# A change to a kernel

A Trainium2 kernel in Tile. Each change is traced through the code before it is run; then its result is given, and at the end why.

## The inputs

From the reference program:

~~~python
kernel_name = 'mk_conv_attn_hybrid_d2_conv_nhwc256_362c03'
~~~

The reference program's inputs, by name, type and shape:

~~~text
x: float32 [1, 64, 64, 256]
L0_conv_W1: float32 [256, 256, 1, 1]
L0_conv_W3: float32 [256, 256, 3, 3]
L0_conv_W5: float32 [256, 256, 5, 5]
L0_conv_Wdw: float32 [768, 1, 3, 3]
L0_conv_Wproj: float32 [256, 256, 1, 1]
L0_conv_temperature: float32 [8, 1, 1]
L1_attn_in_proj_w: float32 [2, 1024, 256]
L1_attn_conv_w: float32 [2, 512, 4]
L1_attn_conv_b: float32 [2, 512]
L1_attn_x_proj_w: float32 [2, 48, 512]
L1_attn_dt_proj_w: float32 [2, 512, 16]
L1_attn_dt_proj_b: float32 [2, 512]
L1_attn_A_log: float32 [2, 512, 16]
L1_attn_Dp: float32 [2, 512]
L1_attn_out_proj_w: float32 [2, 256, 512]
L1_attn_ln_g: float32 [256]
L1_attn_ln_b: float32 [256]
L1_attn_w1: float32 [512, 256]
L1_attn_b1: float32 [512]
L1_attn_w2: float32 [256, 512]
L1_attn_b2: float32 [256]
L1_ffn_Wr: float32 [256, 8]
L1_ffn_br: float32 [8]
L1_ffn_W1: float32 [8, 256, 512]
L1_ffn_b1: float32 [8, 512]
L1_ffn_W2: float32 [8, 512, 256]
L1_ffn_b2: float32 [8, 256]
L1_ffn_gamma: float32 [256]
L1_ffn_beta: float32 [256]
~~~

## The kernel

This version passes the check below. Parts that the changes do not touch are left out, as marked.

~~~python
from contextlib import ExitStack
import concourse.bass as bass
import concourse.tile as tile
from concourse import mybir
from concourse._compat import with_exitstack
from concourse.masks import make_identity
FP = mybir.dt.float32
BF = mybir.dt.bfloat16
I32 = mybir.dt.int32
U32 = mybir.dt.uint32
AF = mybir.ActivationFunctionType
ALU = mybir.AluOpType
# ... lines 13 to 15 left out
P = 128
# ... lines 17 to 19 left out
CT = C // P
N = 512
NCH = NT // N
NB = NT // P
ROWS = N // W
NE = 8
# ... lines 26 to 28 left out
ET = DI // P
DS = 16
# ... lines 31 to 47 left out
    for _ in range(n):
# ... lines 49 to 54 left out
class Ctx:
    def __init__(self, tc, pool, rows, small):
        nc = self.nc = tc.nc
        self.rows = rows
# ... lines 59 to 61 left out
        self.ident = pool.tile([P, P], FP, name="ident")
# ... lines 63 to 74 left out
def layer_norm(cx, pool, new_psum, src, dst, mul=None, rest=0, centred=False, halves=False):
    nc = cx.nc
    xc = src
    def summed(x):
        if halves:
            both = pool.tile([P, N], FP, name="ln_both", tag="ln_rstd", bufs=1)
            nc.vector.tensor_tensor(both, x[:, 0, :], x[:, 1, :], ALU.add)
            yield "PE"
        ps = new_psum()
        if halves:
            nc.tensor.matmul(ps, cx.mean_mat, both, start=True, stop=True)
        else:
            for t in range(CT):
                nc.tensor.matmul(ps, cx.mean_mat, x[:, t, :], start=t == 0, stop=t == CT - 1)
        return ps
    if not centred:
        ps = yield from summed(src)
        yield "DVE"
        xc = pool.tile([P, CT, N], FP, name="ln_xc", tag="ln_xc", bufs=1)
        nc.vector.tensor_tensor(xc, src, ps[:, None, :].to_broadcast([P, CT, N]), ALU.subtract)
    yield "ACT"
    nc.scalar.activation(dst, xc, AF.Square)
    yield "PE"
    ps = yield from summed(dst)
    yield "ACT"
    rstd = pool.tile([P, N], FP, name="ln_rstd", tag="ln_rstd", bufs=1)
    nc.scalar.activation(rstd[0:1, :], ps[0:1, :], AF.Identity, bias=cx.eps[0:1, :])
    row = cx.rows.tile([1, N], FP, name="ln_row", tag="ln_row", bufs=2)
    nc.sync.dma_start(out=row, in_=rstd[0:1, :])
    few = pool.tile([P, N // P], FP, name="ln_few", tag="ln_few", bufs=1)
    nc.sync.dma_start(out=few, in_=row.rearrange("o (p j) -> (o p) j", p=P))
    for at in range(1 + rest):
        yield "POOL" if at == rest else "DMA"
    nc.gpsimd.tensor_tensor(few, few, cx.minus_half, ALU.pow)
    inv = cx.rows.tile([1, N], FP, name="ln_inv", tag="ln_inv", bufs=2)
    nc.sync.dma_start(out=inv.rearrange("o (p j) -> (o p) j", p=P), in_=few)
    nc.sync.dma_start(out=rstd, in_=inv.to_broadcast([P, N]))
    for at in range(1 + rest):
        yield "POOL" if at == rest else "DMA"
    (mul or nc.vector).tensor_tensor(dst, xc, rstd[:, None, :].to_broadcast([P, CT, N]), ALU.mult)
    yield "ACT"
def deviations(cx, few, ps, sq, cols=range(N // P)):
    nc, at = cx.nc, slice(cols[0], cols[-1] + 1)
# ... lines 118 to 124 left out
def spread(cx, ps, diag, few, cols=range(N // P)):
# ... lines 126 to 129 left out
    at = slice(P * cols[0], P * cols[-1] + P)
    cx.nc.tensor.matmul(ps[:, at], cx.mean_mat, diag[:, at], start=True, stop=True)
def conv_phase(cx, xT, w1, w3, w5, temp, qd, kd, vd, uk, uv):
    nc, tc = cx.nc, cx.tc
    HR = 32
    LAG = 24
    TX = W // 4
    with ExitStack() as ctx:
        one = ctx.enter_context(tc.tile_pool(name="a_one", bufs=1))
# ... lines 139 to 143 left out
        pms = ctx.enter_context(tc.tile_pool(name="a_pms", bufs=1, space=PSUM))
# ... lines 145 to 192 left out
            y = tp.tile([P, 4, 32], FP, name="py", tag="t")
            nc.vector.tensor_tensor(y, x, first_of[:, None, :].to_broadcast([P, 4, 32]), ALU.mult)
            ps = pms.tile([P, N], FP, name="ps", tag=f"ps{t}")
# ... lines 196 to 215 left out
        def weights(kind, co, dy, r):
# ... lines 217 to 233 left out
            for i in (3, 5) if kind == "v" else (3,):
                o, store = pair(i)
                w_ = w if i == 3 else w[::-1]
                if kind == "k":
                    madd(x, w_[2], 4.0, w_[0])
                    odd = w_[1]
                else:
# ... lines 241 to 243 left out
                    odd = y
# ... lines 245 to 335 left out
        at = {"load": 0, "job": 0, "used": 0}
# ... lines 337 to 410 left out
        def sides(pad, r0):
            rows = slice(0 if r0 > 1 else r0, r0 + HR)
# ... lines 413 to 472 left out
            ps = pms.tile([P, N], FP, name="ps", tag="ps0")
# ... lines 474 to 478 left out
        def norm_inverse(chunks, ps):
# ... lines 480 to 485 left out
            for j, (_, kind, t, _) in enumerate(chunks):
                back.append(pms.tile([P, N], FP, name="ps", tag=f"ps{j}"))
# ... lines 488 to 519 left out
        with tc.manual_schedule(engines=ORDERED):
# ... lines 521 to 534 left out
            ps = pms.tile([P, N], FP, name="ps", tag="ps0")
# ... lines 536 to 542 left out
            ps = pms.tile([P, N], FP, name="ps", tag="ps1")
# ... lines 544 to 567 left out
            first = inputs("k", 0)
# ... lines 569 to 651 left out
class Early:
    def __init__(self, cx, pool, w_in, w_x, w_dt):
        nc = self.nc = cx.nc
        self.cx, self.pool = cx, pool
# ... lines 656 to 671 left out
    def stage(self, ud, pair):
        nc, cx = self.nc, self.cx
# ... lines 674 to 689 left out
        for h in range(0, ET, 2):
# ... lines 691 to 698 left out
            for v in range(2):
                nc.scalar.activation(
                    xp[:, h + v, 0:N], ps[:, v, :], AF.Identity, bias=cx.col("convb0", h + v)
                )
            yield
def diagonals(cx, tp, d):
    for j in range(ET * 4):
        cx.nc.vector.tensor_scalar(tp[:, j, :], cx.ident, cx.col(f"convw{d}", j), None, ALU.mult)
# ... lines 707 to 710 left out
def attention_phase(cx, early, xT, wproj, qd, kd, vd, x1d, ud):
    nc, tc = cx.nc, cx.tc
    with ExitStack() as ctx:
        one = ctx.enter_context(tc.tile_pool(name="b_one", bufs=1))
        qp = ctx.enter_context(tc.tile_pool(name="b_q", bufs=2))
        ep = ctx.enter_context(tc.tile_pool(name="b_e", bufs=10))
        sp = ctx.enter_context(tc.tile_pool(name="b_s", bufs=4))
        sm = ctx.enter_context(tc.tile_pool(name="b_sm", bufs=1))
        wp = ctx.enter_context(tc.tile_pool(name="b_w", bufs=4))
        op = ctx.enter_context(tc.tile_pool(name="b_o", bufs=2))
        tl = ctx.enter_context(tc.tile_pool(name="b_tl", bufs=1))
# ... lines 722 to 725 left out
        wpj = tl.tile([P, CT, C], FP, name="wpj")
        ones = tl.tile([P, 32], FP, name="ones")
# ... lines 728 to 734 left out
        now, held = [0], [False]
        def bank(nm, odd):
            return pav.tile([P, N], FP, name=nm, tag=f"bank{(now[0] + odd) % 2}")
# ... lines 738 to 745 left out
        def project(c, oT):
            xr = tl.tile([P, CT, N], FP, name="xr", tag="xr")
            nc.sync.dma_start(out=xr, in_=xT[:, N * c : N * c + N].rearrange("(t p) n -> p t n", p=P))
            yield
            x1 = tl.tile([P, CT, N], FP, name="x1", tag="x1")
            for co in range(CT):
# ... lines 752 to 757 left out
                nc.vector.tensor_tensor(x1[:, co, :], xr[:, co, :], ps, ALU.add)
                yield
            nc.sync.dma_start(out=x1d[c], in_=x1)
            if c == NCH - 1:
                return
            u = tl.tile([P, CT, N], FP, name="u", tag="xr")
            yield from layer_norm(cx, tl, aside, x1, u, None, 1, halves=True)
            nc.sync.dma_start(out=ud[c], in_=u)
            yield
        def add(xs, ys, out=None, first=False):
            out = out or [(wp if first else sp).tile([P, 2, N], FP, name="s", tag="s") for _ in xs]
            for x, y, z in zip(xs, ys, out):
                nc.vector.tensor_tensor(z, x, y, ALU.add)
            return out
        def weigh(g, kb, es):
# ... lines 773 to 778 left out
            if kb == NB - 1:
                g.o = sm.tile([P, N], FP, name="o", tag="o")
                nc.scalar.copy(g.o, g.av)
        def gather(g, kb, ss):
            if kb == 7:
                g.sums = [ss]
            elif g.last and kb == NB - 1:
                g.sums.append(ss)
            else:
                for x, y in zip(g.sums[0], ss):
                    nc.gpsimd.dma_start(out=x, in_=y, accum_op=ALU.add)
        def sum_up(g):
            g.den = bank("den", 1)
            for h in range(4):
                for ss in g.sums:
                    nc.tensor.matmul(
                        g.den[32 * h : 32 * h + 32, :], ones, ss[h // 2][:, h % 2, :],
                        start=ss is g.sums[0], stop=ss is g.sums[-1],
# ... lines 797 to 801 left out
            else:
                turning.append(turn(g, rs))
        def turn(g, rs):
            nc.scalar.copy(rs, g.den)
            rows = cx.rows.tile([4, N], FP, name="den_rows", tag="den_rows", bufs=2)
            for h in range(4):
                nc.sync.dma_start(out=rows[h : h + 1, :], in_=rs[32 * h : 32 * h + 1, :])
            yield
            few = sm.tile([P, 4 * N // P], FP, name="den_few", tag="den_few")
            nc.sync.dma_start(out=few, in_=rows.rearrange("h (p j) -> (h p) j", j=4 * N // P))
            yield
            nc.vector.reciprocal(few, few)
            back = cx.rows.tile([4, N], FP, name="den_back", tag="den_back", bufs=2)
            nc.sync.dma_start(out=back.rearrange("h (p j) -> (h p) j", j=4 * N // P), in_=few)
# ... lines 816 to 818 left out
        def divide(g, rs):
            nc.vector.tensor_tensor(g.oT[:, g.t, :], g.o, rs, ALU.mult)
            if g.t == CT - 1 and not g.last:
                queue.append(project(g.c, g.oT))
# ... lines 823 to 828 left out
        for c in range(NCH):
# ... lines 830 to 833 left out
            for t in range(CT):
                g, sums = Group(c, t, oT), None
                for kb in range(NB):
# ... lines 837 to 844 left out
                    for i in range(2):
                        e = ep.tile([P, 2, N], FP, name="e", tag="e")
                        nc.scalar.activation(e, ps[i], AF.Exp)
                        es.append(e)
# ... lines 849 to 856 left out
                    if kb % 8 == 1:
                        sums = add(last[2], es, None, kb == 1)
                    elif kb % 8:
                        add(sums, es, sums)
                    if kb % 8 == 7:
                        gather(g, kb, sums)
# ... lines 863 to 865 left out
                    if turning and kb in (7, 9, 11, 18) and not step(turning[0]):
                        turning.pop(0)
                    if (c, t, kb) == (NCH - 2, 1, 12):
                        queue.append(early.stage(ud, pair))
                    if queue and (held[0] or kb % 2 and 6 < kb < 30):
                        held[0] = False
                        if not step(queue[0]):
                            queue.pop(0)
# ... lines 874 to 877 left out
def general_attention_phase(cx, xT, wproj, over, qs, qd, kd, vd, md, x1d, ud):
    nc, tc = cx.nc, cx.tc
    with tc.tile_pool(name="g_q", bufs=2) as pool:
# ... lines 881 to 885 left out
    with ExitStack() as ctx:
        one = ctx.enter_context(tc.tile_pool(name="g_one", bufs=1))
        kbp = ctx.enter_context(tc.tile_pool(name="g_kb", bufs=1))
        ep = ctx.enter_context(tc.tile_pool(name="g_e", bufs=4))
        sm = ctx.enter_context(tc.tile_pool(name="g_sm", bufs=2))
        tl = ctx.enter_context(tc.tile_pool(name="g_tl", bufs=1))
        psc = ctx.enter_context(tc.tile_pool(name="g_psc", bufs=2, space=PSUM))
        pav = ctx.enter_context(tc.tile_pool(name="g_pav", bufs=2, space=PSUM))
        pmx = ctx.enter_context(tc.tile_pool(name="g_pmx", bufs=1, space=PSUM))
# ... lines 895 to 912 left out
        def rows(p, h):
            r = 64 * (p % 2) + 32 * h
            return slice(r, r + 32)
        def load_pair(p):
            i = p % 2
            for h in range(2):
                nc.sync.dma_start(out=kz[i][64 * h : 64 * h + 32, :], in_=kd[p // 2][rows(p, h), :])
# ... lines 920 to 922 left out
        def maxima(p):
# ... lines 924 to 927 left out
            def load_q(c):
                for h in range(2):
                    nc.gpsimd.dma_start(
                        out=qb[c % 3][64 * h : 64 * h + 32, h, :], in_=qd[p // 2][rows(p, h), N * c : N * c + N]
# ... lines 932 to 949 left out
            nc.tensor.transpose(ps[0:64, 0, 0:P], nmx.rearrange("p h b -> p (h b)"), cx.ident)
# ... lines 951 to 954 left out
        def project(c):
            xr = tl.tile([P, CT, N], FP, name="xr", tag="xr")
# ... lines 957 to 966 left out
            x1 = tl.tile([P, CT, N], FP, name="x1", tag="x1")
            nc.vector.tensor_tensor(x1, xr, ps, ALU.add)
            nc.sync.dma_start(out=x1d[c], in_=x1)
            yield
            u = tl.tile([P, CT, N], FP, name="u", tag="u")
            yield from layer_norm(cx, tl, lambda: pmx.tile([P, 2, N], FP, name="mx", tag="mx")[:, 0, :], x1, u)
            nc.sync.dma_start(out=ud[c], in_=u)
            yield
        def load_qx(p, c):
            q_t = qx[c % 3]
            for h in range(2):
                nc.sync.dma_start(
                    out=q_t[64 * h : 64 * h + 32, h, :], in_=qd[p // 2][rows(p, h), N * c : N * c + N]
# ... lines 980 to 986 left out
        for p in range(4):
# ... lines 988 to 991 left out
            for c in range(NCH):
# ... lines 993 to 1017 left out
                for h in range(2):
                    nc.vector.reciprocal(rs[64 * h : 64 * h + 32, :], av[64 * h + 32 : 64 * h + 64, :])
                    nc.vector.tensor_tensor(
                        oT[rows(p, h), p // 2, N * c : N * c + N],
# ... lines 1022 to 1027 left out
def mamba_phase(cx, early, w_in, w_x, w_out, w1, w2, x1d, ud, bcd, dtd, x2d, u2d, usum):
    nc, tc = cx.nc, cx.tc
    with ExitStack() as ctx:
        one = ctx.enter_context(tc.tile_pool(name="c_one", bufs=1))
        pr = ctx.enter_context(tc.tile_pool(name="c_pr", bufs=2))
        sp = ctx.enter_context(tc.tile_pool(name="c_sp", bufs=1))
        bcp = ctx.enter_context(tc.tile_pool(name="c_bc", bufs=5))
        dtp = ctx.enter_context(tc.tile_pool(name="c_dt", bufs=3))
        up = ctx.enter_context(tc.tile_pool(name="c_u", bufs=3))
        hp = ctx.enter_context(tc.tile_pool(name="c_h", bufs=4))
        ip = ctx.enter_context(tc.tile_pool(name="c_i", bufs=2))
        tl = ctx.enter_context(tc.tile_pool(name="c_tl", bufs=1))
        pda = ctx.enter_context(tc.tile_pool(name="c_pda", bufs=2, space=PSUM))
        py = ctx.enter_context(tc.tile_pool(name="c_py", bufs=1, space=PSUM))
        pmm = ctx.enter_context(tc.tile_pool(name="c_pmm", bufs=2, space=PSUM))
# ... lines 1043 to 1046 left out
        odd = one.tile([P, 2], FP, name="odd")
        nc.vector.tensor_reduce(odd, cx.ident.rearrange("p (a b) -> p b a", b=2), AX.X, ALU.add)
        nc.vector.tensor_scalar(odd[:, 1:2], odd[:, 1:2], 1e33, None, ALU.mult)
        nc.vector.memset(odd[:, 0:1], 0.0)
        for d in range(2):
# ... lines 1052 to 1054 left out
            ):
                if d == 0 and have is not None:
                    lst.append(have)
                    continue
                t_ = one.tile(shape, FP, name=f"{nm}{d}")
                nc.sync.dma_start(out=t_, in_=src[d])
                lst.append(t_)
            aneg.append(one.tile([P, ET * DS], FP, name=f"aneg{d}"))
            halo.append(halos[:, d])
            st = one.tile([P, DI // 32, SQ], FP, name=f"state{d}")
            nc.vector.memset(st, 0.0)
            state.append(st)
            if d == 0:
                taps.append(early.taps)
                continue
            tp = one.tile([P, ET * 4, P], FP, name=f"taps{d}")
            diagonals(cx, tp, d)
            taps.append(tp)
# ... lines 1073 to 1078 left out
        for d in range(2):
            for e in range(ET):
                nc.vector.tensor_scalar(
                    skip[d][:, e, :].rearrange("q (j p) -> q j p", j=4), cx.ident.rearrange("q (p j) -> q j p", j=4),
# ... lines 1083 to 1088 left out
        def mm_psum():
            return pmm.tile([P, N], FP, name="mm", tag="mm")
        def tl_psum():
            return ptl.tile([P, N], FP, name="tl", tag="tl")
        def in_proj(d, u, e):
            ps = mm_psum()
            for t in range(CT):
                nc.tensor.matmul(
                    ps, win[d][:, t, P * e : P * e + P], u[:, t, ::-1] if d else u[:, t, :],
                    start=t == 0, stop=t == CT - 1,
                )
            return ps
        def load_u(i):
            c, d = divmod(i, 2)
            u = early.new_u()
            nc.sync.dma_start(out=u, in_=ud[NCH - 1 - c if d else c])
            gots[i] = {"u": u}
        def in_pair(q, e):
            return [in_proj(q % 2, gots[q]["u"], e), in_proj(q % 2, gots[q]["u"], e + 1)]
        def few():
            return sp.tile([P, N], FP, name="few", tag="few", bufs=3)
        def prepare(q):
            d, got = q % 2, gots[q]
            ps = in_pair(q, 0)
# ... lines 1113 to 1115 left out
            nc.scalar.copy(xp[:, :, 0:3], halo[d])
            for v in range(2):
                nc.scalar.copy(xp[:, v, 3:], ps[v])
            ps = in_pair(q, 2)
            yield
            yield
            for v in range(2):
                nc.scalar.copy(xp[:, 2 + v, 3:], ps[v])
            nc.scalar.copy(halo[d], xp[:, :, N : N + 3])
            for _ in range(4):
                yield
            xc = None
            for e in range(ET + 1):
                if e > 0:
                    xc = got["xc"] = xc or pr.tile([P, ET, N], FP, name="xc", tag="xc")
                    nc.scalar.activation(xc[:, e - 1, :], ps, AF.Identity, bias=cx.col(f"convb{d}", e - 1))
                if e < ET:
                    ps = mm_psum()
                    for k in range(4):
                        nc.tensor.matmul(
                            ps, taps[d][:, 4 * e + k, :], xp[:, e, k : k + N], start=k == 0, stop=k == 3
                        )
                yield
            nc.scalar.activation(xc, xc, AF.Silu)
            exp_and_log()
            yield
            ps = mm_psum()
# ... lines 1143 to 1160 stand in the diff
                    ps = mm_psum()
                    nc.tensor.matmul(ps, wdt[r, P * e : P * e + P], xd[r, :], start=True, stop=True)
                yield
# ... lines 1164 to 1211 stand in the diff
                eng.tensor_tensor(dt[:, e, 0:1], dt[:, e, 0:1], odd[:, 1:2], ALU.add)
                for w, piece in enumerate((dt[:, e, :], x)):
                    nc.sync.dma_start(out=dtd[2 * q + w][e].rearrange("p j n -> (p j) n"), in_=piece)
        def load_first(q, h):
            t_ = got_first[q, h] = ip.tile([P, 4, 2], FP, name="first_r", tag="first_r", bufs=1)
            rows = first_rows.pop((q, h)).rearrange("(c j) e -> c (j e)", j=4)
            nc.sync.dma_start(out=t_.rearrange("p j e -> p (j e)"), in_=rows[:, None].to_broadcast([32, 4, 8]))
        def carry(q, h, part):
            tiles = slice(2 * h, 2 * h + 2)
            if part == 0:
                x = brought[q, h] = ip.tile([P, 2, 2, SQ], FP, name="brought", tag="in")
                first = got_first.pop((q, h)).rearrange("p (a b) e -> p e a b", b=2)[:, :, :, 1]
                a = aneg[q % 2].rearrange("p (e a b k) -> p e a b k", e=ET, a=2, b=2)[:, tiles, :, 1, :]
                nc.gpsimd.tensor_tensor(x, a, first[..., None].to_broadcast([P, 2, 2, SQ]), ALU.mult)
            elif part == 1:
                nc.scalar.activation(brought[q, h], brought[q, h], AF.Exp)
            else:
                old = state[q % 2].rearrange("p (e a b) k -> p e a b k", a=2, b=2)[:, tiles, :, 1, :]
                nc.gpsimd.tensor_tensor(brought[q, h], brought[q, h], old, ALU.mult)
        def load_bc(i, k):
            tiles = []
            for nm, r in (("b", 0), ("c", DS)):
                t_ = bcp.tile([P, N], FP, name=nm, tag=nm)
                rows = bcd[i][r : r + DS, :].rearrange("(s k) n -> k s n", s=4)[k]
                nc.sync.dma_start(out=t_, in_=rows[None].to_broadcast([32, 4, N]))
                tiles.append(t_)
            bcs[i, k] = tiles
        def load_dt(i, e, j):
            tiles = []
            for v, nm in enumerate(("dtr", "dtxr")):
                t_ = dtp.tile([P, 2, N], FP, name=nm, tag=nm)
                rows = dtd[2 * i + v][e, :, j : j + 2, :].rearrange("p j n -> p (j n)")
                nc.sync.dma_start(
                    out=t_.rearrange("p j n -> p (j n)"), in_=rows[:, None].to_broadcast([32, 4, 2 * N])
                )
                tiles.append(t_)
            dts[i, e, j] = tiles
        def output(i):
            c, d = divmod(i, 2)
            g = gots[i]["xc"]
            if d == 0:
                m_of[c] = tl.tile([P, CT, N], FP, name="m", tag="m", bufs=2)
            for co in range(CT):
                ps = mm_psum()
                for f in range(ET):
                    nc.tensor.matmul(
                        ps, wout[d][:, f, P * co : P * co + P], g[:, f, :], start=f == 0, stop=f == ET - 1
                    )
                yield
                if d == 0:
                    nc.scalar.copy(m_of[c][:, co, :], ps)
                else:
                    nc.vector.tensor_tensor(m_of[c][:, co, :], m_of[c][:, co, :], ps, ALU.add)
            yield
# ... lines 1266 to 1281 stand in the diff
            ]
            for f in range(FT):
                ps = tl_psum()
                for t in range(CT):
                    nc.tensor.matmul(ps, w1s[:, t, P * f : P * f + P], hn[:, t, :], start=t == 0, stop=t == CT - 1)
                yield "ACT"
                a = a1[f // 2][:, f % 2, :]
                nc.scalar.activation(a, ps, AF.Identity, scale=0.01, bias=b1c[:, f : f + 1])
                yield "PE"
                nc.vector.scalar_tensor_tensor(a, ps, cx.col("b1", f), a, ALU.add, ALU.max)
            x2 = m
            for co in range(CT):
                ps = tl_psum()
# ... lines 1295 to 1298 left out
                yield "DMA"
                yield "PE"
# ... lines 1301 to 1304 left out
            u2 = tl.tile([P, CT, N], FP, name="u2", tag="hn")
            yield from layer_norm(cx, tl, tl_psum, x2, u2, nc.gpsimd, 2)
            nc.sync.dma_start(out=u2d[c], in_=u2)
            nc.vector.tensor_reduce(usum[:, :, c : c + 1], u2, AX.X, ALU.add)
            yield "DMA"
        def start():
            got, xp = gots[0], early.xp
            x1 = tl.tile([P, CT, N], FP, name="x1", tag="a1b")
            nc.gpsimd.dma_start(out=x1, in_=x1d[NCH - 1])
            un = tl.tile([P, CT, N], FP, name="un", tag="hn")
            norm = layer_norm(cx, tl, tl_psum, x1, un, nc.gpsimd)
            gots[1] = {"u": un}
            nc.scalar.copy(halo[0], xp[:, :, N : N + 3])
            xc = got["xc"] = pr.tile([P, ET, N], FP, name="xc", tag="xc")
# ... lines 1319 to 1324 left out
            pd = mm_psum()
            for e in range(ET):
                nc.tensor.matmul(pd[0:nx, :], wx[0][:, e, :], xc[:, e, :], start=e == 0, stop=e == ET - 1)
            xd = few()[0:nx, :]
            nc.scalar.copy(xd, pd[0:nx, :])
            nc.sync.dma_start(out=bcd[0], in_=xd[DR:nx, :])
            load_bc(0, 0)
            ex = early.wide("ex")[:, :, 0:N]
            dt = got["dt"] = sp.tile([P, ET, N], FP, name="dt", tag="dt")
            def soft(e):
                ps = mm_psum()
                nc.tensor.matmul(ps, wdt[0:DR, P * e : P * e + P], xd[0:DR, :], start=True, stop=True)
                nc.scalar.activation(ex[:, e, :], ps, AF.Abs, bias=cx.col("dtb0", e))
                nc.vector.tensor_scalar(dt[:, e, :], ps, cx.col("dtb0", e), 0.0, ALU.add, ALU.max)
                nc.scalar.activation(ex[:, e, :], ex[:, e, :], AF.Exp, scale=-1.0)
            def rest(e):
                rd = few()
                nc.vector.tensor_scalar(rd, ex[:, e, :], -1.0, -1.0, ALU.mult, ALU.add)
                nc.vector.scalar_tensor_tensor(rd, rd, 1.0, ex[:, e, :], ALU.add, ALU.add)
                nc.vector.tensor_tensor(dt[:, e, :], dt[:, e, :], rd, ALU.add)
            def log(e):
                nc.scalar.activation(ex[:, e, :], ex[:, e, :], AF.Ln, bias=1.0)
# ... lines 1347 to 1349 left out
            for v in range(2):
                dt_piece(0, v, 0, ex, nc.vector)
# ... lines 1352 to 1369 left out
            zs = in_pair(0, ET)
# ... lines 1371 to 1376 left out
            for h in range(2):
                z = sp.tile([P, 2, N], FP, name="z", tag="z", bufs=3)
                got.setdefault("z", []).append(z)
                for f in range(2):
                    nc.scalar.copy(z[:, f, :], zs[f])
                if h == 0:
                    zs = in_pair(0, ET + 2)
                    for v in range(2):
                        dt_piece(0, v, 1, ex)
# ... lines 1386 to 1390 left out
            dt_piece(0, 0, 2, ex)
            yield
            dt_piece(0, 1, 2)
            yield
            for z in got["z"]:
                nc.scalar.activation(z, z, AF.Silu)
            exp_and_log()
            dt_piece(0, 0, 3, ex)
            yield
            dt_piece(0, 1, 3)
            yield
        def ahead():
            wc = win[0][:, 0, :].rearrange("p (f c) -> p f c", f=ET)
            near, far = win[0][:, 1, 0:P], win[0][:, 1, P : 2 * P]
            m, g = m_of[NCH - 1], gots[2 * NCH - 1]["xc"]
            x1 = early.wide("x1")[:, 0:CT, 0:N]
            nc.sync.dma_start(out=x1, in_=x1d[NCH - 1])
            less, b1p = slab(ET), slab(FT)
            for f in range(ET):
                nc.scalar.activation(
                    wc[:, f, :], wout[1][:, f, :], AF.Identity, scale=-1.0 / C, accum_out=less[:, f : f + 1]
                )
                yield
            for f in range(ET):
                nc.scalar.activation(wc[:, f, :], wout[1][:, f, :], AF.Identity, bias=less[:, f : f + 1])
                yield
            nc.scalar.activation(far, cx.mean_mat, AF.Identity, scale=-1.0)
            nc.gpsimd.tensor_tensor(near, cx.ident, far, ALU.add)
            ps = mm_psum()
# ... lines 1420 to 1429 left out
            end.update(wc=wc, x1=x1, b1p=b1p, centred=[mm_psum() for _ in range(CT)])
# ... lines 1431 to 1440 left out
            end["sum"] = [tl_psum(), None]
# ... lines 1442 to 1447 left out
        def plain(co, *parts):
            for v in parts:
                if v == "x":
                    a, b = cx.ident, end["x1"][:, co, :]
                elif v == "m":
                    a, b = cx.ident, m_of[NCH - 1][:, co, :]
                else:
                    a, b = wout[1][:, v, P * co : P * co + P], gots[2 * NCH - 1]["xc"][:, v, :]
                nc.tensor.matmul(end["sum"][co], a, b, start=v == "x", stop=False)
        def ending():
# ... lines 1458 to 1464 left out
            g = gots[2 * NCH - 1]["xc"]
# ... lines 1466 to 1475 left out
            few = tl.tile([P, N // P], FP, name="ln_few", tag="ln_few")
            deviations(cx, few, mm_psum(), sq)
            plain(1, 2, 3)
            plain(0, 3)
            rs = mm_psum()
            spread(cx, rs, bcp.tile([P, N], FP, name="diag", tag="b"), few)
            hn = dtp.tile([P, CT, N], FP, name="hn_end", tag="dtxr")
            for t in range(CT):
                nc.vector.scalar_tensor_tensor(
                    hn[:, t, :], xc[:, t, :], cx.col("lng", t), rs, ALU.mult, ALU.mult
# ... lines 1486 to 1490 left out
            halves = [tl.tile([P, 2, N], FP, name="a1a", tag=tag) for tag in ("ln_xc", "a1b")]
            def up_proj(f):
                pv[f] = mm_psum() if f < 2 else pair[:, f - 2, :]
                for t in range(CT):
                    nc.tensor.matmul(
                        pv[f], w1s[:, t, P * f : P * f + P], hn[:, t, :], start=t == 0, stop=t == CT - 1
                    )
            def leaky(f):
                a = halves[f // 2][:, f % 2, :]
                nc.scalar.activation(a, pv[f], AF.Identity, scale=0.01, bias=b1c[:, f : f + 1])
# ... lines 1501 to 1522 left out
            nc.scalar.activation(m[:, 0, :], end["sum"][0], AF.Identity, bias=cx.col("b2", 0))
            nc.vector.tensor_scalar(m[:, 1, :], end["sum"][1], cx.col("b2", 1), None, ALU.add)
            nc.sync.dma_start(out=x2d[c], in_=m)
            pm = mm_psum()
# ... lines 1527 to 1529 left out
            u2 = tl.tile([P, CT, N], FP, name="u2", tag="hn")
# ... lines 1531 to 1533 left out
            pz, pl = ptl.tile([P, N], FP, name="tl", tag="tl"), mm_psum()[:, 0:NE]
# ... lines 1535 to 1543 left out
            few2 = tl.tile([P, N // P], FP, name="ln_few", tag="ln_few")
            deviations(cx, few2, mm_psum(), u2)
# ... lines 1546 to 1549 left out
            nc.scalar.activation(z.rearrange("p j e -> p (j e)"), pz[:, 0 : NE * N // P], AF.Identity, scale=1.0 / NT)
# ... lines 1551 to 1555 left out
            rs = mm_psum()
            spread(cx, rs, bcp.tile([P, N], FP, name="diag", tag="b"), few2)
            for t in range(CT):
                nc.vector.tensor_tensor(u2[:, t, :], x2c[:, t, :], rs, ALU.mult)
            nc.scalar.dma_start(out=u2d[c], in_=u2)
        end, used, slab_of = {}, [2 * P], [win[0][:, 1, :]]
        def slab(n):
            used[0] += n
            return slab_of[0][:, used[0] - n : used[0]]
        slots = [
# ... lines 1566 to 1572 stand in the diff
                return
            i, e, k, j = slots[n]
            da = das[n] = pda.tile([P, 2, N], FP, name="da", tag="da")
            for v in range(2):
                a = SQ * (4 * e + j + v) + k
                nc.scalar.activation(
                    da[:, v, :], dts[i, e, j][0][:, v, :], AF.Exp, scale=aneg[i % 2][:, a : a + 1]
                )
        def inflow(n):
            if n >= len(slots):
                return
            i, e, k, j = slots[n]
            u = us[n] = up.tile([P, 2, N], FP, name="dbx", tag="dbx")
# ... lines 1586 to 1590 left out
        def recur(n):
            i, e, k, j = slots[n]
            da, u = das[n], us.pop(n)
            h = hs[n] = hp.tile([P, 2, N], FP, name="h", tag="h")
            if n % SPS in POOLED:
# ... lines 1596 to 1600 left out
            if n % SPS not in POOLED:
# ... lines 1602 to 1605 left out
        def bring(n, pool=False):
# ... lines 1607 to 1612 left out
            x, old = us[n][:, 1, 0:1], brought[i, e // 2][:, e % 2, j // 2, k : k + 1]
            if pool:
                nc.gpsimd.tensor_tensor(x, x, old, ALU.add)
            else:
                nc.scalar.activation(x, x, AF.Identity, bias=old)
        def keep(n):
            i, e, k, j = slots[n]
            g = 4 * e + j
            nc.scalar.copy(state[i % 2][:, g : g + 2, k], das.pop(n)[:, :, N - 1])
        def sum_states(n, js=range(4)):
            i, e, k, _ = slots[n]
            if k == 0:
                ys[i, e] = py.tile([P, N], FP, name="y", tag="y")
                nc.tensor.matmul(ys[i, e], skip[i % 2][:, e, :], gots[i]["xc"][:, e, :], start=True, stop=False)
            for j in js:
                nc.tensor.matmul(
                    ys[i, e][32 * j : 32 * j + 32, :], cx.sel, hs[n + j // 2][:, j % 2, :],
                    start=False, stop=k == SQ - 1,
                )
            if 3 in js:
                del hs[n], hs[n + 1]
        def close(i, e):
            g, z = gots[i]["xc"], gots[i]["z"]
# ... lines 1636 to 1649 stand in the diff
        needs = ["PE"]
        with tc.manual_schedule(engines=ORDERED):
            gots[0] = {"u": early.u}
            begin = start()
            step(begin)
            coming = prepare(1)
            tails, prep, out, last = [], None, None, None
            for n, (i, e, k, j) in enumerate(slots):
                at = n % SPS
                if at == 0:
# ... lines 1660 to 1677 left out
                if n > 0 and (n - 1) % SPS in POOLED:
                    pooled(n - 1)
                if j == 2 and n > 2 and (n - 3) % SPS in POOLED:
                    sum_states(n - 3)
                if j == 0 and n > 0:
                    if (n - 2) % SPS not in POOLED:
# ... lines 1684 to 1688 left out
                if 1 <= at <= 3 and out is not None:
                    step(out)
                    if at == 3:
                        out = None
                        if (i - 1) % 2:
                            tails.append(tail((i - 1) // 2))
                if at == 0 and i > 0:
                    for z in gots[i]["z"]:
                        nc.scalar.activation(z, z, AF.Silu)
                    exp_and_log()
                if i == 0:
                    step(begin)
                step(prep, LATE.get(at, 1) if i == 0 else 1)
# ... lines 1702 to 1709 stand in the diff
                    carry(i + (at > 16), at < 16, 1)
# ... lines 1711 to 1717 stand in the diff
                            tails.pop(0)
                            needs[0] = "PE"
            ending()
def router(cx, slab, logits_ps):
    nc = cx.nc
    logits, nmax, ex, tot = slab(NE), slab(1), slab(NE), slab(1)
    nc.vector.tensor_tensor(logits, logits_ps, cx.col("br", 0, NE), ALU.add)
    nc.vector.tensor_reduce(nmax, logits, AX.X, ALU.max, negate=True)
    nc.scalar.activation(ex, logits, AF.Exp, bias=nmax)
    nc.vector.tensor_reduce(tot, ex, AX.X, ALU.add)
    nc.vector.reciprocal(tot, tot)
    rw = slab(NE)
    nc.vector.tensor_scalar(rw, ex, tot, CAPACITY / NT, ALU.mult, ALU.min)
# ... lines 1731 to 1738 left out
    nc.scalar.activation(ex2, top, AF.Exp, bias=nmax2)
# ... lines 1740 to 1743 left out
    nc.scalar.activation(tw[:, 1:2], near, AF.Exp, scale=tot2)
# ... lines 1745 to 1749 left out
def expert_phase(cx, experts, x2d, u2d, outT):
    nc, tc = cx.nc, cx.tc
    with ExitStack() as ctx:
        one = ctx.enter_context(tc.tile_pool(name="d_one", bufs=1))
        io = ctx.enter_context(tc.tile_pool(name="d_io", bufs=3))
        hp = ctx.enter_context(tc.tile_pool(name="d_h", bufs=2))
        tl = ctx.enter_context(tc.tile_pool(name="d_tl", bufs=2))
        pmm = ctx.enter_context(tc.tile_pool(name="d_pmm", bufs=4, space=PSUM))
        po = ctx.enter_context(tc.tile_pool(name="d_po", bufs=2, space=PSUM))
        pln = ctx.enter_context(tc.tile_pool(name="d_pln", bufs=2, space=PSUM))
# ... lines 1760 to 1775 left out
        for k in range(2):
# ... lines 1777 to 1789 left out
            w2s.append(w2k)
        ps = pln.tile([P, N], FP, name="ln", tag="ln")
# ... lines 1792 to 1794 left out
        def finish(c, r, x):
            o = io.tile([P, CT, N], FP, name="o", tag="o")
            yield from layer_norm(
                cx, tl, lambda: pln.tile([P, N], FP, name="ln", tag="ln"), r, o, centred=True, halves=True
# ... lines 1799 to 1813 left out
        def last_chunk(u, x, h):
            c, both = NCH - 1, (range(0, N // P // 2), range(N // P // 2, N // P))
            r = tl.tile([P, CT, N], FP, name="r", tag="r")
            sq = io.tile([P, CT, N], FP, name="sq", tag="u")
            o = io.tile([P, CT, N], FP, name="o", tag="o")
            few = tl.tile([P, N // P], FP, name="ln_few", tag="ln_few", bufs=1)
            diag = tl.tile([P, N], FP, name="diag", tag="ln_rstd", bufs=1)
            stat = [pln.tile([P, N], FP, name="ln", tag="ln") for _ in range(2)]
            for t in range(CT):
                nc.scalar.activation(x[:, t, :], x[:, t, :], AF.Identity, bias=cx.col("beta", t))
# ... lines 1824 to 1845 left out
            deviations(cx, few, stat[0], sq, both[0])
            part(both[1], 1)
            spread(cx, stat[1], diag, few, both[0])
            deviations(cx, few, stat[0], sq, both[1])
            write(both[0])
            spread(cx, stat[1], diag, few, both[1])
            write(both[1])
        behind = None
        with tc.manual_schedule(engines=ORDERED):
            for c in range(NCH):
                u, h = u_next, hp.tile([P, 2, FT, N], FP, name="h", tag="h")
                for k in range(2):
                    for f in range(FT):
                        ps = pmm.tile([P, N], FP, name="mm", tag="mm")
# ... lines 1860 to 1863 left out
                        nc.scalar.activation(h[:, k, f, :], ps, AF.Gelu, bias=b1s[k][:, f : f + 1])
# ... lines 1865 to 1874 left out
                r = tl.tile([P, CT, N], FP, name="r", tag="r")
# ... lines 1876 to 1886 left out
):
# ... lines 1888 to 1890 left out
    cx = Ctx(tc, const, dram, small)
    cx.gmat_in = gmat
    usum = const.tile([P, CT, NCH - 1], FP, name="usum")
    cx.tw = const.tile([P, 2], FP, name="tw")
    cx.which = const.tile([P, NE], U32, name="which")
    cx.rows_of = const.tile([P, 2, 2], U32, name="rows_of")
    lane = const.tile([P, 2], I32, name="lane")
    nc.gpsimd.iota(lane, [[1, 2]], base=0, channel_multiplier=2)
    cx.lanes = const.tile([P, 2], FP, name="lanes")
# ... lines 1900 to 1933 left out
    with tc.tile_pool(name="early", bufs=1) as pool:
# ... lines 1935 to 1938 left out
    with tc.If(nc.values_load(beyond[0:1, 0:1]) > 0):
        general_attention_phase(cx, xT, wproj, over, qd, qg, kd, vd, md, x1g, ug)
        with tc.tile_pool(name="early", bufs=1) as pool:
            early = Early(cx, pool, w_in, w_x, w_dt)
            early.load()
            with tc.tile_pool(name="g_psx", bufs=2, space=PSUM) as psx:
# ... lines 1945 to 1947 left out
def _layout(i):
# ... lines 1949 to 1980 left out
    small = np.concatenate([fields[n] for n, _ in _FIELDS], axis=1)
# ... lines 1982 to 2004 left out
def kernel(**inputs):
    import numpy as np
    import concourse.bacc as bacc
    from concourse.bass_utils import run_bass_kernel_spmd
# ... lines 2009 to 2019 left out
~~~

## The check

Each version is built for the chip and then run in the instruction-level simulator with its race detector on. The run must end, and the outputs must be finite and agree with the reference within bounds. A version can fail by a data race, a semaphore race, a deadlock, NaN or inf, wrong values, a read of memory that it has not written, or a refusal by the build. The simulator fills memory that was never written with NaN and refuses most reads of bytes that still belong to an earlier tile. Tile gives a tile its slot at its first write; tiles of one tag take their slots in the order in which the code first writes them, while other ready work may be reordered; a deadlock over slots is found when the kernel is built.

## Change 1, to the kernel above

~~~diff
--- before.py
+++ after.py
@@ -1143,18 +1143,23 @@
             nx = DR + 2 * DS
             for e in range(ET):
                 nc.tensor.matmul(ps[0:nx, :], wx[d][:, e, :], xc[:, e, :], start=e == 0, stop=e == ET - 1)
+            z_of(q, 0)
             yield
             xd = few()[0:nx, :]
             nc.scalar.copy(xd, ps[0:nx, :])
+            keep_z(q, 0)
+            z_of(q, 1)
             at = 0 if d else DR
             nc.sync.dma_start(out=bcd[q], in_=xd[at : at + 2 * DS, :])
             yield
             r = slice(32 * d, 32 * d + DR)
             ex = dt = None
             for e in range(ET + 1):
+                if e == 0:
+                    keep_z(q, 1)
                 if e > 0:
                     ex = early.wide("ex")[:, :, 0:N] if e == 1 else ex
-                    dt = dt or sp.tile([P, ET, N], FP, name="dt", tag="dt")
+                    dt = got["dt"] = dt or sp.tile([P, ET, N], FP, name="dt", tag="dt")
                     nc.scalar.activation(ex[:, e - 1, :], ps, AF.Abs, bias=cx.col(f"dtb{d}", e - 1))
                     nc.scalar.activation(dt[:, e - 1, :], ps, AF.Relu, bias=cx.col(f"dtb{d}", e - 1))
                 if e < ET:
@@ -1164,48 +1169,61 @@
             nc.scalar.activation(ex, ex, AF.Exp, scale=-1.0)
             yield
             rds, sums = {}, {}
-            for e in range(ET + 2):
+            def rounding(e):
+                rds[e] = few()
+                nc.scalar.activation(rds[e], ex[:, e, :], AF.Identity, scale=-1.0, bias=-1.0)
+                nc.scalar.add(rds[e], rds[e], 1.0)
+            def total(e):
+                sums[e] = mm_psum()
+                for v, x in enumerate((rds.pop(e), ex[:, e, :], dt[:, e, :])):
+                    nc.tensor.matmul(sums[e], cx.ident, x, start=v == 0, stop=False)
+            def logs(e):
+                nc.scalar.activation(ex[:, e, :], ex[:, e, :], AF.Ln, bias=1.0)
+            def keep_dt(e):
+                nc.scalar.copy(dt[:, e, :], sums[e])
+                if q < 2:
+                    return
+                h = e // 2
+                if e % 2 == 0:
+                    firsts[q, h] = ip.tile([P, 2], FP, name="first", tag="first")
+                nc.scalar.copy(firsts[q, h][:, e % 2 : e % 2 + 1], sums[e][:, 0:1])
+                if e % 2:
+                    first_rows[q, h] = cx.rows.tile([P, 2], FP, name="first_row", tag="first_row", bufs=2)
+                    nc.sync.dma_start(out=first_rows[q, h], in_=firsts[q, h])
+            rounding(0)
+            yield
+            for e in range(ET + 1):
+                if e > 0:
+                    keep_dt(e - 1)
                 if e < ET:
-                    rd = rds[e] = few()
-                    nc.scalar.activation(rd, ex[:, e, :], AF.Identity, scale=-1.0, bias=-1.0)
-                    nc.scalar.add(rd, rd, 1.0)
-                if e > 1:
-                    nc.scalar.copy(dt[:, e - 2, :], sums.pop(e - 2))
-                if 0 < e <= ET:
-                    ps = sums[e - 1] = mm_psum()
-                    for v, x in enumerate((rds.pop(e - 1), ex[:, e - 1, :], dt[:, e - 1, :])):
-                        nc.tensor.matmul(ps, cx.ident, x, start=v == 0, stop=v == 2)
+                    total(e)
+                if e < ET - 1:
+                    rounding(e + 1)
+                if 0 < e < 3:
+                    keep_z(q, e + 1)
                 yield
-            nc.scalar.activation(ex, ex, AF.Ln, bias=1.0)
-            zs = in_pair(q, ET)
-            yield
-            got["dt"] = dt
-            for at, (v, e) in enumerate(((0, 0), (1, 0), (0, 1), (0, 2), (0, 3), (1, 1))):
-                if at == 3 and q > 1:
+                if e < ET:
+                    logs(e)
+                    if e < 2:
+                        z_of(q, e + 2)
+                    nc.tensor.matmul(sums[e], cx.ident, ex[:, e, :], start=False, stop=True)
+                if e > 0:
+                    dt_piece(q, 1, e - 1)
+                if e == 1 and q + 1 < 2 * NCH:
+                    load_u(q + 1)
+                if e == ET and q > 1:
                     load_first(q, 0)
-                dt_piece(q, v, e, ex)
-                if at in (0, 2):
-                    z = sp.tile([P, 2, N], FP, name="z", tag="z", bufs=3)
-                    got.setdefault("z", []).append(z)
-                if at < 4:
-                    nc.scalar.copy(z[:, at % 2, :], zs[at % 2])
-                if at == 1:
-                    zs = in_pair(q, ET + 2)
-                    if q + 1 < 2 * NCH:
-                        load_u(q + 1)
                 yield
+        def z_of(q, e):
+            zs[e] = in_proj(q % 2, gots[q]["u"], ET + e)
+        def keep_z(q, e):
+            if e % 2 == 0:
+                gots[q].setdefault("z", []).append(sp.tile([P, 2, N], FP, name="z", tag="z", bufs=3))
+            nc.scalar.copy(gots[q]["z"][e // 2][:, e % 2, :], zs.pop(e))
         def dt_piece(q, v, e, ex=None, eng=nc.gpsimd):
             dt, xc = gots[q]["dt"], gots[q]["xc"]
             if v == 0:
                 eng.tensor_tensor(dt[:, e, :], dt[:, e, :], ex[:, e, :], ALU.add)
-                if q < 2:
-                    return
-                if e == 0:
-                    firsts[q] = ip.tile([P, ET], FP, name="first", tag="first", bufs=1)
-                nc.gpsimd.tensor_tensor(firsts[q][:, e : e + 1], dt[:, e, 0:1], odd[:, 0:1], ALU.add)
-                if e % 2:
-                    first_rows[q, e // 2] = cx.rows.tile([P, 2], FP, name="first_row", tag="first_row", bufs=2)
-                    nc.sync.dma_start(out=first_rows[q, e // 2], in_=firsts[q][:, e - 1 : e + 1])
             else:
                 x = few()
                 eng.tensor_tensor(x, dt[:, e, :], xc[:, e, :], ALU.mult)
@@ -1266,16 +1284,25 @@
         def tail(c):
             m = m_of[c]
             hn = tl.tile([P, CT, N], FP, name="hn", tag="hn")
-            yield from layer_norm(cx, tl, tl_psum, m, hn, nc.gpsimd, 2)
-            x1 = tl.tile([P, CT, N], FP, name="x1", tag="ln_xc")
+            x1 = tl.tile([P, CT, N], FP, name="x1", tag="a1b")
             nc.sync.dma_start(out=x1, in_=x1d[c])
+            waits = 0
+            for need in layer_norm(cx, tl, tl_psum, m, hn, nc.gpsimd, 2):
+                waits += need == "DMA"
+                if need != "DMA" or waits > 3:
+                    yield need
+                    continue
+                yield "PE" if waits < 3 else "ACT"
+                if waits > 1:
+                    nc.scalar.copy(m[:, waits - 2, :], ps)
+                if waits < 3:
+                    ps = tl_psum()
+                    nc.tensor.matmul(ps, cx.ident, m[:, waits - 1, :], start=True, stop=False)
+                    nc.tensor.matmul(ps, cx.ident, x1[:, waits - 1, :], start=False, stop=True)
             for t in range(CT):
                 nc.scalar.activation(
                     hn[:, t, :], hn[:, t, :], AF.Identity, scale=cx.col("lng", t), bias=cx.col("lnb", t)
                 )
-            yield "DMA"
-            yield "POOL"
-            nc.gpsimd.tensor_tensor(m, x1, m, ALU.add)
             yield "PE"
             a1 = [
                 tl.tile([P, 2, N], FP, name="a1a", tag="ln_xc"), tl.tile([P, 2, N], FP, name="a1b", tag="a1b"),
@@ -1566,7 +1593,7 @@
             (i, e, k, j) for i in range(2 * NCH) for e in range(ET) for k in range(SQ) for j in (0, 2)
         ]
         SPS = ET * SQ * 2
-        firsts, first_rows, got_first, brought = {}, {}, {}, {}
+        zs, firsts, first_rows, got_first, brought = {}, {}, {}, {}, {}
         gots, bcs, dts, m_of, das, us, ys, hs = {}, {}, {}, {}, {}, {}, {}, {}
         def decay(n):
             if n >= len(slots):
@@ -1636,14 +1663,14 @@
             nc.vector.tensor_tensor(g[:, e, :], ys.pop((i, e)), z[e // 2][:, e % 2, :], ALU.mult)
         there = set()
         CARRY = {30: (0, 0), 31: (0, 2), 9: (1, 0), 11: (1, 2)}
-        POOLED = {4, 10, 12, 18, 28}
+        POOLED = {0, 4, 8, 12, 16, 20, 28}
         AHEAD = 5
         LATE = {0: 0, 1: 0, 2: 0, 3: 0, 5: 2, 6: 2, 7: 5, 15: 2, 16: 2, 17: 2}
         LONG = {1, 9, 17, 24}
         FULL = {
-            "PE": {0, 1, 2, 3, 4, 5, 6, 7, 9, 18, 19, 20, 21, 23, 24, 25, 27, 29},
-            "ACT": {0, 6, 7, 8, 9, 16, 17, 18, 19, 20, 21, 22, 23, 30, 31},
-            "POOL": {0, 1, 2, 4, 24, 25, 26, 27, 28, 29, 30, 31},
+            "PE": {0, 1, 2, 3, 4, 5, 6, 7, 9, 10, 18, 19, 20, 21, 22, 24, 27, 29},
+            "ACT": {0, 6, 7, 8, 9, 12, 13, 14, 15, 16, 18, 20, 22, 23, 29, 30, 31},
+            "POOL": {0, 1, 2, 4, 5, 8, 9, 12, 13, 16, 17, 20, 21, 22, 23, 25, 27, 28, 29, 30, 31},
             "DVE": {8, 11, 16, 24},
             "DMA": {},
         }
@@ -1702,8 +1729,6 @@
                 if at >= SPS - AHEAD and i + 2 < 2 * NCH:
                     coming = coming or prepare(i + 2)
                     step(coming)
-                if i > 0 and at in (2, 4):
-                    dt_piece(i, 1, 2 if at == 2 else 3)
                 if at == 1 and i > 1:
                     load_first(i, 1)
                 elif at in (10, 30) and 1 < i + (at > 16) < 2 * NCH:
@@ -1711,7 +1736,7 @@
                 if i == 2 * NCH - 1 and at in (4, 5, 6, 7, 10, 11, 12, 13, 15, 17, 19, 21, 23, 25, 27, 28, 29, 30):
                     last = last or ahead()
                     step(last)
-                for _ in range(1 + (i == 2 * NCH - 1 and at in (4, 6, 7))):
+                for _ in range(1 + 0):
                     if tails and (i == 2 * NCH - 1 or at not in FULL[needs[0]]):
                         needs[0] = next(tails[0], None)
                         if needs[0] is None:
~~~

### Trace

1. The hunks in order.
- prepare, first hunk: `z_of(q, 0)`, `keep_z(q, 0)`, `z_of(q, 1)` and `keep_z(q, 1)` move the z projections earlier. This touches PSUM tag "mm" (bufs 2) and tag "z" (bufs 3). `got["dt"]` is set at the dt tile's creation.
- prepare, second hunk: the log term joins the identity sum in PSUM, `keep_dt` evacuates it and takes "first" (now [P, 2], two slots) and "first_row", and all four `dt_piece(q, 1, e)` calls run here.
- dt_piece: the v == 0 arm loses its first code.
- tail: x1 moves to tag "a1b", and x1 + m is done on PE inside the layer_norm steps.
- `zs` dictionary added; POOLED and FULL changed; the late `dt_piece(i, 1, 2|3)` removed; the tail's extra steps in the last i removed.

2. mm slots around x_proj. `ps` holds one bank and `z_of(q, 0)` the other. After the yield, `nc.scalar.copy(xd, ps[0:nx, :])` and `keep_z(q, 0)` read both, and only then does `z_of(q, 1)` write. In the dt loop at e = 0, `keep_z(q, 1)` precedes the loop's first `mm_psum()` that would need its slot. At most two banks are live, and each reuse stands after its reader.

3. mm slots in the sum loop.
- e = 0: `total(0)` takes A with start on v == 0 and stop=False; `z_of(q, 2)` takes B; the last matmul into `sums[0]` has start=False, stop=True.
- e = 1: `keep_dt(0)` frees A, `total(1)` takes it, `keep_z(q, 2)` frees B, `z_of(q, 3)` takes B.
- e = 2: `keep_dt(1)` frees A for `total(2)`, then `keep_z(q, 3)` frees B.
- e = 4: `keep_dt(3)` only.

Can B's start=True clear A's open sum? The Trainium skill's PSUM page says first_mm clears bits over the whole 2 KiB bank it writes and only that bank. [P, 512] fp32 fills one bank, so A and B never share bits.

4. Is the sum the same? Formerly rd + ex + dt was copied to dt and log(1 + ex) added after. Now `total(e)` adds rd, ex and dt, `logs(e)` overwrites ex[:, e, :] after total's matmul read it, and the last matmul adds the log. The matmul read and the ACT overwrite are tracked accesses of one tile. `keep_dt` then writes dt. The terms match.

5. first. Was `odd[:, 0:1]` needed? It is zero by `nc.vector.memset(odd[:, 0:1], 0.0)`, so the old instruction copied dt's column 0. The new one copies `sums[e][:, 0:1]`, before `odd[:, 1:2]` is added in dt_piece, so the value carries no 1e33. Keys (q, 0) and (q, 1) are filled after e = 1 and e = 3. `load_first(q, 0)` comes at e == ET, after both; `load_first(i, 1)` comes at at == 1 of the next i. The [P, 2] shape matches the rearrange.

6. All pieces written? `dt_piece(q, 1, e - 1)` runs for e = 1..4, pieces 0 to 3, each after `keep_dt(e - 1)`. q = 0 has its own calls in `start`. The removed late calls would have been duplicates. `got["dt"]` exists from the dt loop's e = 1, before any use.

7. few, bufs 3: xd, rd0, rd1, rd2, x0, rd3, x1, x2, x3. rd2 takes xd's slot, and xd's last matmul lies in the dt loop. x0 takes rd0's, read by `total(0)`. rd3 takes rd1's, read by `total(1)`. Each reader stands earlier in program order.

8. z, bufs 3: does `keep_z(q, 2)` wait on a later instruction? z0(q) takes the third slot; z1(q) needs z0(i) free, which close(i, 1) reads. Lines 1113 to 1115 are left out; with two yields there, `keep_z(q, 2)` falls at step 26, which with five steps ahead is at = 20. At i = 0 the LATE sums put step 26 at at = 19. e = 1's slots end at at = 15, so its close falls shortly after 16. The margin is a few slots, and it closes unless that count has several yields too many.

9. u: `load_u(q + 1)` is in the e == 1 half-step after `z_of(q, 3)`, the last reader of u(q). No cycle arises.

10. tail. layer_norm with rest = 2 gives DVE, ACT, PE, ACT, DMA, DMA, POOL, DMA, DMA, POOL, ACT. waits = 1: matmul of m[0] and x1[0]. waits = 2: copy into m[0], then matmul of half 1. waits = 3: copy into m[1]. waits = 4: plain yield. Does the overwrite of m spoil the norm? `xc` was formed from src at the DVE step, earlier, and later steps read only xc and dst. `ps` is assigned before each copy. Tag a1b: x1's last reader is the waits = 2 matmul, before the new a1b tile's first write. ACT and PE are legal on these PSUM tiles.

11. POOLED. All entries are even, so j = 0. Pooled pair n is summed at n + 3 by `sum_states(n - 3)`, and the next pair at n + 4. Entries 0, 8 and 16 have k = 0, so the start matmul into `ys` moves to n + 3, still ahead of k = 1's. No entry is 6, 14, 22 or 30, so close keeps its place. hs at n + 3 needs four tiles, hp has bufs 4. Lines 1596 to 1612 are left out.

12. FULL and tail pace. Every needs value has a key. A tail begun fresh at at = 3 of i = 2·NCH − 2 steps at 8, 9, 10, 11, 17, 23, 25, 26, 27, 28, then once per slot in the last i, ending near at = 26, short of 32. Can earlier tails lag so that m's two slots clash? A hand count gives more than 64 slots for a middle tail, but the same count applied to the old tables also exceeds 64, so the left-out lines (1660 to 1677, ORDERED) must matter. This stays open as the main risk.

13. Weighing. No printed line yields a stale read, a wrong sum or an illegal operand. The riskiest new access is the open accumulation in `sums[e]` across `z_of`, closed by one bank per mm slot. The residual risk is a slot deadlock from the slower tail tables. The forecast is that it passes.

Verdict before the run: it passes the check (chance of passing: 68 in 100).

### Result

The version deadlocked.

~~~text
DeadlockException: Deadlock detected!
Tile dtr_16403 (needed by I-16404, InstDMACopy from kernel.py::1262) is waiting for a slot of tag 'dtr' (without tag= or offset=, a tile's tag is its name) of pool 'c_dt' (bufs=3); all of that tag's slots are held by dtr_16189, dtr_16239, dtr_16357.
Tile m_16323 (needed by I-16341, InstTensorCopy from kernel.py::1280) is waiting for a slot of tag 'm' (without tag= or offset=, a tile's tag is its name) of pool 'c_tl' (bufs=2); all of that tag's slots are held by m_13658, m_14985.
Tile dbx_16393 (needed by I-16394, InstTensorTensor from kernel.py::1613) is waiting for a slot of tag 'dbx' (without tag= or offset=, a tile's tag is its name) of pool 'c_u' (bufs=3); all of that tag's slots are held by dbx_16331, dbx_16347, dbx_16373.
Tile mm_16368 (needed by I-16369, InstMatmult from kernel.py::1135) is waiting for a slot of tag 'mm' (without tag= or offset=, a tile's tag is its name) of pool 'c_pmm' (bufs=2); all of that tag's slots are held by mm_16324, mm_16342.
If the tiles on a line above must be live at the same time, raise bufs= for their tag or give some of them another tag.
  line 2041, in kernel: with tile.TileContext(nc) as tc:
~~~

## Trying a fix

Step 12 named it. I-16341, `nc.scalar.copy(m_of[c][:, co, :], ps)`, needs m_16323 while m_13658 and m_14985 hold both slots. The new `FULL` paces one tail per 96 slots against 64 between chunks. The dtr, dbx and mm lines likely follow. A late tail must catch up.

~~~diff
--- before.py
+++ after.py
@@ -1737,6 +1737,6 @@
                     last = last or ahead()
                     step(last)
-                for _ in range(1 + 0):
-                    if tails and (i == 2 * NCH - 1 or at not in FULL[needs[0]]):
+                for _ in range(1 + (len(tails) > 1)):
+                    if tails and (len(tails) > 1 or i == 2 * NCH - 1 or at not in FULL[needs[0]]):
                         needs[0] = next(tails[0], None)
                         if needs[0] is None:
~~~

A second queued tail lets the late one take two ungated steps a slot. Recounted from slot 0 of i = 2c + 2, its subtraction from `m` falls by slot 73, before slot 98, where `m` of c + 2 is written. The period settles at 64, and the last tail ends at slot 29 of the last i. The risk is `end["sum"]` in the one likely `tl` bank, or a later fault; it weighs little against the count. Chance of passing: 82 in 100.

The patched version passed the check.

The pass confirms that letting a late tail advance ends the slot deadlock; the patched version was not run on a chip. It cures the fault and keeps the change's tables, but gives up their gating while a second tail is queued. Opening more slots in `FULL` is another place to mend. The slot counts are by hand and take the left-out lines of `tail` (1295 to 1298 and 1301 to 1304) to hold no yield, one `tl` bank was a guess at left-out lines, and neither edited line was tested alone.

## Why change 1 failed

In an ordered schedule, a slot's last reader must not wait, through its engine's order or its inputs, on the write that reuses the slot; standing before that write makes sure of it where the last reader of each buffer does so. With `bufs=2` on `m`, a tail has to end its reads before `output` copies into the chunk after next. The rule comes from the code and the message. Before the change the sets in `FULL` left enough open slots: by the printed yields, a backlogged tail took 64 slots, as many as a chunk.

On a chip. The build stops while the instructions are being ordered, so no program exists and nothing reaches a chip.

The trace in hindsight. Step 12 went wrong. It asked whether "earlier tails lag so that m's two slots clash", then left it as an open risk, because "the same count applied to the old tables also exceeds 64". That holds only for the first tail, which under the old tables is queued at slot 3, first steps at 8 and ends at about 89. The next starts at 90 and ends at about 153, so the old pace settles at 64. The second tail's last compute read of `m` falls at about 140, ahead of the write at 162.

Under the new tables a second tail starts at about 104 and would reach that read only at about 169. Carrying the count into a second tail, with `tails[0]` served one at a time, would have shown the two cases part. The count for the last tail, ending near 26, assumed a fresh start, which a lagging queue does not give.

Step 8 has one figure wrong: by the printed `LATE`, the steps at i = 0 reach 26 at at = 20, not 19, which only adds to its margin.

To carry over. When a change edits the table that decides in which slots a background generator may advance, or the yields that the table gates, run its yields by hand over successive rounds, with the backlog carried over, until the pattern repeats or a reuse fails, and compare the last reader of each buffer with the write that reuses its slot.
